# A change to a kernel

A Trainium2 kernel in raw Bass. Each change is traced through the code before it is run; then its result is given, and at the end why.

## The inputs

From the reference program:

~~~python
kernel_name = 'mk_early_fusion_d1_tok_img2048_r4_1f2298'
~~~

The reference program's inputs, by name, type and shape:

~~~text
x: float32 [8, 256, 64, 2]
txt: float32 [8, 128, 512]
L0_tok_log_dt: float32 [256]
L0_tok_log_w_real: float32 [256, 64]
L0_tok_w_imag: float32 [256, 64]
L0_attn_W_to_kv: float32 [128, 512]
L0_attn_W_compress: float32 [64, 128]
L0_attn_ln_gamma: float32 [64]
L0_attn_ln_beta: float32 [64]
L0_attn_W_q_comp: float32 [64, 64]
L0_attn_W_kv_comp: float32 [128, 64]
L0_attn_W_comp2lat: float32 [128, 64]
L0_attn_W_out_res: float32 [512, 128]
L0_attn_b_out_res: float32 [512]
L0_ffn_gate_weight: float32 [8, 512]
L0_ffn_gate_w: float32 [8, 352, 512]
L0_ffn_up_w: float32 [8, 352, 512]
L0_ffn_down_w: float32 [8, 512, 352]
L0_ffn_sh_gate_w: float32 [704, 512]
L0_ffn_sh_up_w: float32 [704, 512]
L0_ffn_sh_down_w: float32 [512, 704]
~~~

## The kernel

This version passes the check below. Parts that the changes do not touch are left out, as marked.

~~~python
from contextlib import ExitStack
import concourse.bass as bass
import numpy as np
from concourse import mybir
F32 = mybir.dt.float32
I32 = mybir.dt.int32
U32 = mybir.dt.uint32
F16 = mybir.dt.float16
BF16 = mybir.dt.bfloat16
ALU = mybir.AluOpType
ACT = mybir.ActivationFunctionType
AX = mybir.AxisListType
P = 128
B, H, N, D = 8, 256, 64, 512
TXT = 128
S = H + TXT
# ... lines 17 to 19 left out
DC = 64
E, EG = 8, 4
F = 352
KC = D // P
FCH = [0, P, F - P]
BLK = 2 * KC * F + len(FCH) * D
# ... lines 26 to 28 left out
HALF = N
PW, AW = 64, 8
HC = 32
NCHUNK = H // HC
# ... lines 33 to 37 left out
WORK = 8784
# ... lines 39 to 46 left out
MCH = 11
GCH, UCH = 6, 5
# ... lines 49 to 52 left out
for b in range(1, B):
    UNITS[SH_UNITS * b - 3:SH_UNITS * b + 1] = [(b, 0)] + [(b - 1, u) for u in range(MCH, SH_UNITS)]
# ... lines 55 to 60 left out
class Steps:
    def __init__(self, sem, names, looped=False):
        self.sem, self.names, self.looped, self.done = sem, list(names), looped, 0
        assert len(set(self.names)) == len(self.names)
    def at(self, name, i=0):
        n = self.names.index(name) + 1
        if not self.looped:
            return n
        return (i + 1) * len(self.names) + n
# ... lines 70 to 73 left out
    def now(self, name):
        assert self.names[self.done % len(self.names)] == name, (name, self.names[self.done % len(self.names)])
        self.done += 1
        return self.sem
def columns(items):
    cols, at = {}, 0
    for name, width in items:
# ... lines 81 to 84 left out
ROPE, NROPE = columns([("cos", S), ("sin", S), ("mask", P)])
# ... lines 86 to 101 left out
def fill(cols, n, values):
    t = np.zeros((P, n), np.float32)
    for name, value in values.items():
# ... lines 105 to 110 left out
def rope_table():
    dim = np.arange(0, DC, 2, dtype=np.float32) / np.float32(DC)
    inv = np.float32(1.0) / np.power(np.float32(10000.0), dim, dtype=np.float32)
# ... lines 114 to 116 left out
    table = fill(ROPE, NROPE, {"cos": np.concatenate([cos] * 4), "sin": np.concatenate([-sin, sin, -sin, sin])})
    halves = np.concatenate([np.where(np.arange(P)[None, :] > p, NEG, 0.0), np.eye(P)], axis=1).astype(np.float32)
    at = ROPE["mask"][0]
    table[:, at:at + P] = np.ascontiguousarray((halves.view(np.uint32) >> 16).astype(np.uint16)).view(np.float32)
    return table
# ... lines 122 to 133 left out
def build(nc, a):
    with ExitStack() as ctx:
        def sb(name, shape, dt=F32):
            return ctx.enter_context(nc.sbuf_tensor(name, shape, dt))
        def sem(name):
            return ctx.enter_context(nc.semaphore(name))
        def steps(name, names, looped=False):
            return Steps(sem(name), names, looped)
        big = sb("big", [P, NB * BLK])
        work = sb("work", [P, WORK])
# ... lines 144 to 146 left out
        PS = ctx.enter_context(nc.psum_tensor("PS", [P, 8, 512], F32))
        def cut(tile, at, *dims):
            n = int(np.prod(dims))
            v = tile[:, at:at + n]
            if len(dims) == 1:
                return v
            names = "abcd"[:len(dims)]
            return v.rearrange(f"p ({' '.join(names)}) -> p {' '.join(names)}", **dict(zip(names, dims)))
# ... lines 155 to 161 left out
        htok = cut(big, HT0, NT, D)
        Q = H * AW
        Y = cut(big, 0, B * AW, P)
        G3 = 3 * Q
        COS, U, V = cut(big, 4 * Q, G3), cut(big, 7 * Q, Q), cut(big, 8 * Q, Q)
        R2 = 9 * Q + NPAR + NROPE
        SIN = cut(big, R2, G3)
        ZR, WR, B1 = (COS[:, k * Q:(k + 1) * Q] for k in range(3))
        ZI, WI_, B2 = (SIN[:, k * Q:(k + 1) * Q] for k in range(3))
        P2, G1, G2 = ([cut(big, R2 + (3 + 2 * k + u) * Q, Q) for u in range(2)] for k in range(3))
# ... lines 172 to 183 stand in the diff
        PAR0 = 9 * Q
        par, rope = cut(big, PAR0, NPAR), cut(big, PAR0 + NPAR, NROPE)
        WB = cut(big, NB * BLK - AW * DC, AW, DC)
        TXT_T0 = cut(big, XT1_AT, AW, P)
        assert XT1_AT + AW * P <= NB * BLK - AW * DC and HT0 + 22 * D >= R2 + 9 * Q
# ... lines 189 to 199 left out
        set_v = steps("set_v", [
            "xk", "xk2", "xf", "xf2", "xbits", "xnum", "xden", "xrec", "xe", "x", "rho", "rho8", "rho64", "s", "k", "k2", "s1", "s2", "s3", "r", "r2"]
            + [f"{x}{k}" for k in "zw" for x in ("n", "m", "f")]
            + ["a2", "b2", "m2", "im2", "den", "rden", "em", "sh2", "emsh", "t2", "er", "t3", "ei", "p1", "p2", "p3", "Dr", "p4", "p5", "p6", "Di",
               "al0", "al1", "be0", "be1"]
            + [f"{x}{g}" for g in GROUPS for x in ("kt",)]
            + ["A1", "A2", "B1", "U", "B2", "V"] + [f"{x}{g}" for g in range(2) for x in ("sin", "cos")])
        set_a = steps("set_a", ["ew", "xt", "th", "mag_zw", "mag_b", "sh", "ch"] + [f"t{g}" for g in GROUPS]
                      + [f"{x}{g}" for g in GROUPS for x in ("sin", "abs", "cos")])
        FIRSTS = ("cos_zw", "sin_zw", "b1_re", "b1_im", "b2_re", "b2_im")
        set_g = steps("set_g", [f"first_{x}" for x in FIRSTS] + ["wsum", "cos2", "sin2"])
# ... lines 211 to 223 stand in the diff
        tr_v = steps("tr_v", [f"bank{k}" for k in range(0, 2 * B, 2)])
        tr_a = steps("tr_a", [f"bank{k}" for k in range(1, 2 * B, 2)])
        XK, XF, XTH, XBITS = (cut(work, k * H, H) for k in (4, 6, 8, 9))
        BASE, RHOB = cut(work, 12 * H, 3 * H), cut(work, 16 * H, 3 * H)
        DT, EW, WI, S_, KS, TH, SH, CH, RZ, RW, RHO, R, X1, X2 = (
            SA[0], SA[1], SA[2], SA[3], SA[4], SA[5], SA[6], SA[7], BASE[:, 0:H], BASE[:, H:2 * H], RHOB[:, 2 * H:3 * H], BASE[:, 2 * H:3 * H], SA[8], SA[9])
        X3, X4, X5 = SA[10], SA[11], SA[15]
        AL, BE = SH, CH
        assert 19 * H <= 16 * H + 2 * Q
        def tok_sync(sp):
            sp.dma_start(cut(work, 0, 2 * H), a["dt_w"]).then_inc(s_dt, 16)
# ... lines 235 to 242 left out
            sp.wait_ge(set_v.sem, set_v.at("V"))
            sp.dma_start(htok[:, 22:24, :], a["txt"][:, 0:2, :]).then_inc(s_txt[0], 16)
            sp.dma_start(TXT_T0.rearrange("p a t -> p (a t)"), a["txt_T"][:, 0:AW * P]).then_inc(s_txt_T[0], 16)
            sp.wait_ge(tok_p.sem, tok_p.at(f"mm{NCHUNK - 1}b"))
            sp.dma_start(TXT_T1[:, 0].rearrange("p a t -> p (a t)"), a["txt_T"][:, AW * P:2 * AW * P]).then_inc(s_txt_T[1], 16)
            sp.dma_start(htok[:, 6:12:3, :], a["txt"][:, 2:4, :]).then_inc(s_txt[1], 16)
            sp.wait_ge(cm_p.sem, cm_p.at("c0"))
            sp.dma_start(TXT_T1[:, 1:3].rearrange("p k a t -> p (k a t)"), a["txt_T"][:, 2 * AW * P:]).then_inc(s_txt_T[2], 16)
            sp.dma_start(htok[:, 12:22:3, :], a["txt"][:, 4:8, :]).then_inc(s_txt[2], 16)
        def by_8(x):
            return x.rearrange("p (h a) -> p h a", a=AW)
        def powers(x):
            return by_8(x)[:, :, 1:AW]
        def group(x, g):
            return x[:, g * Q:(g + 1) * Q]
        def firsts_done(eng):
            eng.wait_ge(set_g.sem, set_g.at(f"first_{FIRSTS[-1]}"))
        def tok_scalar(act):
# ... lines 261 to 267 left out
            for j in range(1, AW):
                last = act.activation(MAG_ZW[:, :, j - 1], RHOB[:, 0:2 * H], ACT.Exp, scale=float(j))
            last.then_inc(set_a.now("mag_zw"), 1)
            for j in range(1, AW):
# ... lines 272 to 278 left out
            for g in GROUPS:
                for j in range(1, AW):
# ... lines 281 to 283 left out
                    else:
                        last = act.activation(out.bitcast(I32), (RZ, RW)[g], ACT.Copy, scale=float(j) * TURN_STEPS)
# ... lines 286 to 295 left out
            act.wait_ge(set_g.sem, set_g.at("wsum"))
            for x, part, mean in (("kv", pc("to_kv"), ec("centre_kv")), ("c", pc("compress_T"), ec("centre_c"))):
                act.activation(part, part, ACT.Copy, accum_out=mean).then_inc(wb_a.now(x + "_sum"), 1)
                act.wait_ge(wb_a.sem, wb_a.at(x + "_sum"))
                act.activation(mean, mean, ACT.Copy, scale=-1.0 / (D if x == "kv" else DC)).then_inc(wb_a.now(x + "_mean"), 1)
                act.wait_ge(wb_a.sem, wb_a.at(x + "_mean"))
# ... lines 302 to 313 stand in the diff
            tables(0)
            tables(1)
            load_norm(act, 0)
            load_norm(act, 1)
            for n in CHUNKS:
                if n + 2 < NCHUNK:
                    tables(n + 2)
                for x in range(2):
                    act.wait_ge(tok_p.sem, tok_p.at(f"mm{n}{'ab'[x]}"))
# ... lines 323 to 330 stand in the diff
                if n == NCHUNK - 2:
                    split(act, 0)
                    split(act, 1)
        def load_norm(act, q):
            if q >= 2:
                act.wait_ge(nm_square, q - 1)
            act.dma_start(stage_of(q % 2), a["shared"][:, q * SP_COLS:(q + 1) * SP_COLS]).then_inc(nm_load[q % 2], 16)
        def square_norm(act, q):
            act.wait_ge(nm_load[q % 2], 16 * (q // 2 + 1))
            act.activation(stage_of(q % 2), stage_of(q % 2), ACT.Square, accum_out=NORM[:, q:q + 1]).then_inc(nm_square, 1)
            if q + 2 < MCH:
                load_norm(act, q + 2)
# ... lines 343 to 347 left out
            return PS[:, 4 + k % 4, :].rearrange("p (a t b) -> p t a b", a=4, t=2)
        def hc(x):
            return x.rearrange("p (h c) -> p h c", c=B)
        def grid(x):
            return x.rearrange("p (h c a) -> p h c a", c=8, a=8)
        def slow(x, n, h0, h1):
# ... lines 354 to 359 stand in the diff
            for name, out, value in zip(FIRSTS, (cos_zw, sin_zw, b1[0:HALF], b1[HALF:P], b2[0:HALF], b2[HALF:P]),
                                        (1.0, 0.0, 1.0, 0.0, 0.0, 1.0)):
                pool.memset(out, value).then_inc(set_g.now(f"first_{name}"), 1)
                pool.wait_ge(set_g.sem, set_g.at(f"first_{name}"))
            pool.wait_ge(s_par, 16)
            pool.wait_ge(set_v.sem, set_v.at("m2"))
            pool.tensor_tensor(pc("out_res_T"), pc("to_kv"), pc("out_res_T"), ALU.add).then_inc(set_g.now("wsum"), 1)
            pool.wait_ge(set_v.sem, set_v.at("V"))
            pool.wait_ge(set_a.sem, set_a.at("cos2"))
            pool.tensor_tensor(powers(B1), powers(B1), powers(MAG_B), ALU.mult).then_inc(set_g.now("cos2"), 1)
# ... lines 370 to 383 stand in the diff
            v = nc.vector
            def own():
                dve.wait_ge(set_v.sem, set_v.last())
            act_done = lambda name: dve.wait_ge(set_a.sem, set_a.at(name))
            dve.wait_ge(s_dt, 16)
# ... lines 389 to 410 left out
            v.tensor_scalar(RHOB[:, H:2 * H], RHO, 8.0, None, ALU.mult).then_inc(set_v.now("rho8"), 1)
            v.tensor_scalar(RHOB[:, 0:H], RHO, 64.0, None, ALU.mult).then_inc(set_v.now("rho64"), 1)
# ... lines 413 to 418 left out
            for n, c in enumerate((C1, C2, C3)):
# ... lines 420 to 457 left out
            v.tensor_tensor(X1, X3, WI, ALU.mult).then_inc(set_v.now("p1"), 1)
            v.tensor_tensor(X5, X2, EW, ALU.mult).then_inc(set_v.now("p2"), 1)
# ... lines 460 to 483 left out
            over = lambda x: x.unsqueeze(2).broadcast_to([P, H, B])
            v.tensor_tensor(hc(U), hc(CR), over(AL), ALU.mult).then_inc(set_v.now("A1"), 1)
            v.tensor_tensor(hc(V), hc(CR), over(BE), ALU.mult).then_inc(set_v.now("A2"), 1)
            own()
            v.tensor_tensor(hc(CR), hc(CI), over(BE), ALU.mult).then_inc(set_v.now("B1"), 1)
            own()
            v.tensor_tensor(U, U, CR, ALU.add).then_inc(set_v.now("U"), 1)
            v.tensor_tensor(hc(CI), hc(CI), over(AL), ALU.mult).then_inc(set_v.now("B2"), 1)
            own()
            v.tensor_tensor(V, V, CI, ALU.subtract).then_inc(set_v.now("V"), 1)
            act_done("mag_zw")
            for g in range(2):
                sin, cos, mag = powers(group(SIN, g)), powers(group(COS, g)), MAG_ZW[:, g * H:(g + 1) * H, :]
                act_done(f"cos{g}")
                v.tensor_tensor(sin, sin, mag, ALU.mult).then_inc(set_v.now(f"sin{g}"), 1)
# ... lines 499 to 519 stand in the diff
                for half in range(2):
                    mm = pe.matmul(PS[HALF * half:HALF * (half + 1), 7, part * DC:(part + 1) * DC],
                                   pc("to_kv")[:, part * DC:(part + 1) * DC], pc("compress_T"), start=True, stop=True)
            mm.then_inc(wb_p.now("wb"), 1)
            pe.wait_ge(s_late, 16)
            pe.wait_ge(wb_a.sem, wb_a.at("wb"))
            pe.wait_ge(set_v.sem, set_v.at("cos1"))
            keep_warm(pe, 9)
            for n in CHUNKS:
                u = n % 2
# ... lines 530 to 549 stand in the diff
            if k >= 4:
                t = tr_v if k % 2 == 0 else tr_a
                pe.wait_ge(t.sem, t.at(f"bank{k - 4}"))
            for x in range(4):
                mm = pe.transpose(PS[:, 4 + k % 4, x * P:(x + 1) * P], Y[:, 4 * k + x, :], ident)
            mm.then_inc(tr_p.now(f"bank{k}"), 1)
# ... lines 556 to 560 left out
        def alloc(*dims, dt=F32):
            at = area[0]
            area[0] += int(np.prod(dims))
            assert area[0] <= PAR0 or at >= R2 and area[0] <= HT0
            return cut(big, at, *dims)
        CH_T, QR = alloc(S), alloc(S)
        area[0] = R2
        CN = alloc(PAIRS, 3, 2 * DC)
        KROT, TQ, TK, VS, OT = alloc(S), alloc(S), alloc(S), alloc(3, P), alloc(S)
        CSQ = alloc(2 * 6, DC)
        WO = alloc(D)
        PR = [alloc(6 * P) for _ in range(2)]
# ... lines 573 to 575 left out
        RX = [cut(big, k * D, D) for k in range(3)]
        XS = [cut(big, (3 + k) * D, D).bitcast(F16) for k in range(3)]
# ... lines 578 to 581 left out
        def small(*dims):
            at = st_at[0]
            st_at[0] += int(np.prod(dims))
            return cut(work, at, *dims)
        ST, MV, RS, VT, CVAR, CRS = small(NT, 6), small(NT, 2), small(NT), small(NT), small(NT), small(NT)
        NMAX, NMS, SUM, RSUM = small(2, 3), small(2, 3), small(2, 3), small(2, 3)
        NORM, NB_MAX, KSC, OSC = small(MCH), small(6), small(1), small(1)
# ... lines 589 to 612 left out
        AC = [small(F).bitcast(F16) for _ in range(2)]
# ... lines 614 to 617 left out
        assert st_at[0] <= WORK
        EXPC = cut(work, sc_at, SLOT_TILES, E)
        X = [cut(big, HT0 + slot_of(0, 2) * D + u * D, D) for u in range(4)]
        XT = [XT[0], cut(work, x_at, D), cut(big, XT1_AT + 2 * D, D), XT[1]]
        assert HT0 + slot_of(0, 2) * D + 2 * D == XT1_AT
# ... lines 623 to 625 left out
        XT_SH = [x_turned(work, ro_at), x_turned(big, XT1_AT)]
        look_at = R2 + D + -(R2 + D) % 8
        XT_LOOK = [x_turned(big, look_at + u * 3 * D) for u in range(2)]
        assert (SHARED_BLOCK + 3) * BLK <= look_at and look_at + 6 * D <= (SHARED_BLOCK + 4) * BLK
        A_HIGH, A_LOW = (cut(work, ro_at + 3 * D + k * GCH * S // 2, GCH * S // 2).bitcast(F16).rearrange("p (m x) -> p m x", m=GCH) for k in range(2))
        SG_SH = [cut(work, ro_at + 3 * D + GCH * S, S), cut(work, x_at + PIECE, S)]
        assert ro_at + 3 * D + GCH * S + S <= st_at[0] and PIECE + S <= 2 * D
        TXT_T1 = cut(work, ro_at, 3, AW, P)
        STAGE = [STAGE0, cut(work, x_at, PIECE)]
        STAGE_SHARED = STAGE + [cut(work, ro_at + 3 * AW * P + k * PIECE, PIECE) for k in range(2)]
        STAGE_LATE = STAGE + [cut(big, BLK - (2 - k) * PIECE, PIECE) for k in range(2)] + [cut(work, ro_at + k * PIECE, PIECE) for k in range(2)]
        STAGE_LATE.append(cut(big, HT0 + slot_of(0, 2) * D, PIECE))
        assert 3 * AW * P + 2 * PIECE <= 3 * D + GCH * S + S and 6 * D + 2 * PIECE <= BLK and PIECES == 8 and 2 * PIECE <= 3 * D
# ... lines 639 to 648 left out
        cm_p = steps("cm_p", ["c0", "c1", "wo", "c2", "c3"])
        cm_a = steps("cm_a", ["cn0", "cn1", "wo", "cn2", "cn3"])
        SPREAD = ["d", "d2", "ve", "vo", "eps"]
        LN_PAIRS = ((0, 1), (1, 2), (2, PAIRS))
        ln_v = steps("ln_v", [x for g, (p0, p1) in enumerate(LN_PAIRS) for x in (
            [f"st{p}_{w}" for p in range(p0, p1) for w in W6] + [f"{x}_{g}" for x in SPREAD + ["sq", "cv"]]
            + [f"vc{p}" for p in range(p0, p1)] + [f"chn_{g}"])])
        ln_g = steps("ln_g", ["crs_0"] + [f"hb0_{w}" for w in W6] + ["crs_1"] + [f"hb1_{w}" for w in W6] + ["crs_2"]
                     + [f"hb{p}_{w}" for p in range(2, PAIRS) for w in W6])
        at_p = steps("at_p", [f"{x}{i}" for i in range(PAIRS) for x in (
            ["ct", "q", "qr", "k", "v", "kr", "sc0_", "sc1_", "pt0_", "pt1_", "ptb", "O0_", "O1_"] + [f"out{w}_" for w in OUT_ORDER])])
        at_a = steps("at_a", [f"{x}{i}" for i in range(PAIRS) for x in (
            ["chT", "vs"] + [f"exp{bt}{t}_" for bt in range(2) for t in (1, 2, 0)] + ["pt0_", "pt1_", "oT"])])
        at_v = steps("at_v", [f"{x}{i}" for i in range(PAIRS) for x in (
            ["q1", "q2", "q", "k1", "k2", "k", "mx01_", "mx02_", "mx00_", "nms0_", "mx11_", "mx12_", "mx10_", "nms1_", "rsum", "ptb"])])
        oa_v = steps("oa_v", [f"h{w}_{i}" for i in range(PAIRS) for w in OUT_ORDER])
        os_v = steps("os_v", [f"st{w}_{i}" for i in range(PAIRS) for w in W6])
# ... lines 666 to 673 left out
        C_BANK = (0, 4, 4, 6)
        def compress(pe, p):
            pe.wait_ge(s_txt_T[min(p, 2)], 16)
            for j in range(3):
                for part in range(AW):
                    for half in range(2):
# ... lines 680 to 684 left out
                        mm = pe.matmul(PS[:, C_BANK[p] + half, j * DC:(j + 1) * DC], x, WB[rows, part, :], start=(part == 0), stop=(part == AW - 1))
            mm.then_inc(cm_p.now(f"c{p}"), 1)
        def turn_tensor_prologue(pe):
            pe.wait_ge(wb_a.sem, wb_a.at("wb"))
# ... lines 689 to 700 left out
        def copy_turned(act, k):
            act.wait_ge(tr_p.sem, tr_p.at(f"bank{k}"))
            act.activation(tr_out(k), tr_in(k), ACT.Copy).then_inc(tr_a.now(f"bank{k}"), 1)
# ... lines 704 to 738 left out
        def squares(dve, g, p0, p1):
            v, at = nc.vector, slice(p0 * 6, p1 * 6)
            cn, sq = cn_groups(p0, p1), CSQ[:, 0:6 * (p1 - p0), :]
            dve.wait_ge(cm_a.sem, cm_a.at(f"cn{p1 - 1}"))
# ... lines 743 to 750 left out
        def scale_c(dve, g, p0, p1):
            at = slice(p0 * 6, p1 * 6)
            dve.wait_ge(ln_g.sem, ln_g.at(f"crs_{g}"))
            cn = cn_groups(p0, p1)
            nc.vector.tensor_tensor(cn, cn, CRS[:, at].unsqueeze(2).broadcast_to([P, (p1 - p0) * 6, DC]), ALU.mult).then_inc(
# ... lines 756 to 768 left out
        def c_scale(pool, g, p0, p1):
            at = slice(p0 * 6, p1 * 6)
            pool.wait_ge(ln_v.sem, ln_v.at(f"vc{p1 - 1}"))
# ... lines 772 to 776 left out
        def gpsimd_prologue(pool):
# ... lines 778 to 782 left out
            pool.tensor_tensor(gate_T[:], gate_T[:], lc("w_scale").broadcast_to([P, KC * E]), ALU.mult).then_inc(s_gate16, 1)
# ... lines 784 to 802 left out
        for n in range(43, B * SH_UNITS):
            u = UNITS[n][1]
            if n < 86:
                count_here = 0 if u in UP_UNITS else 2 if u >= MCH else 1
# ... lines 807 to 809 left out
            else:
                count_here = 2 if n in (97, 98) else int(n < 97 or u in (2, 4, 5, 7, 9, MCH))
                LATE_COUNT[n] = min(count_here, len(LATE_PIECES) - PIECES - sum(LATE_COUNT))
        assert sum(LATE_COUNT) == len(LATE_PIECES) - PIECES
# ... lines 814 to 826 left out
        def piece_out(q, part):
            if q < SHARED_PIECES:
                at = 2 * SHARED0 + (part * SHARED_PIECES + q) * SP_COLS
                return WEIGHTS16[:, at:at + SP_COLS]
            block, k = piece_of(q)
            at = (2 * block + part) * BLK + k * PIECE
            return WEIGHTS16[:, at:at + PIECE]
        def place(q):
            if q < SHARED_PIECES:
                return q % 4 if q < MCH else q % 2
# ... lines 837 to 853 left out
        def load_piece(eng, q):
            if q < 2:
                eng.wait_ge(nm_square, MCH - q)
# ... lines 857 to 861 left out
            if q == 2:
                eng.wait_ge(tok_p.sem, tok_p.at(f"mm{NCHUNK - 1}b"))
            if PLACES[q] in (4, 5):
                eng.wait_ge(ff_p, after(6, MCH - 1))
            if PLACES[q] == 6:
                for b in range(2):
                    eng.wait_ge(s_out[b], 3 * 16)
            eng.dma_start(stage(q), piece_in(q)).then_inc(s_stage[PLACES[q]], 16)
# ... lines 870 to 876 stand in the diff
                act.wait_ge(ln_g.sem, ln_g.at(f"hb{PAIRS - 1}_5"))
            if q == FIRST_OF[6]:
                for b in range(2):
                    act.wait_ge(s_out[b], 3 * 16)
            if q == FIRST_OF[5]:
# ... lines 882 to 889 left out
                for b in range(4, 6):
                    act.wait_ge(s_out[b], 3 * 16)
            if q >= SHARED_PIECES and piece_of(q) == (8, 3):
                act.wait_ge(s_out[6], 3 * 16)
            act.activation(piece_out(q, 0), stage(q), ACT.Copy, scale=W_SCALE).then_inc(sp_high, 1)
# ... lines 895 to 901 stand in the diff
            pe.wait_ge(wb_a.sem, wb_a.at("wb"))
            pe.matmul(PS[:, 7, 0:MCH], lc("ones"), NORM, start=True, stop=True).then_inc(nb_p, 1)
        def bound(dve):
            v = nc.vector
            def own():
# ... lines 907 to 911 left out
            up = PS[:, 7, 1:MCH]
# ... lines 913 to 925 left out
        def moments(dve, i, h):
            v = nc.vector
            t0 = i * 6 + 3 * "ab".index(h)
            at = slice(t0, t0 + 3)
# ... lines 930 to 935 left out
        def deviation(pool, i, h):
            t0 = i * 6 + 3 * "ab".index(h)
            pool.wait_ge(xm_v.sem, xm_v.at(f"m_eps{i}{h}"))
            pool.tensor_tensor(RS[:, t0:t0 + 3], RS[:, t0:t0 + 3], lc("minus_half")[:, 0:3], ALU.pow).then_inc(xm_g.now(f"rs{i}{h}"), 1)
        def norm_row(dve, t):
            i, w = t // 6, t % 6
            dve.wait_ge(xm_g.sem, xm_g.at(f"rs{i}{'ab'[w // 3]}"))
# ... lines 943 to 946 left out
        def row_high(act, t):
# ... lines 948 to 950 left out
            act.activation(XS[t % 3][:, 0:D], RX[t % 3], ACT.Copy).then_inc(lg_high, 1)
# ... lines 952 to 962 left out
        def bank_free(pe, n):
# ... lines 964 to 971 left out
            if u >= MCH:
                pe.wait_ge(ff_add, b * 3 + u - MCH + 1)
# ... lines 974 to 977 left out
        def logits(pe, k, x):
            if k:
                pe.wait_ge(lg_read, k)
            for t in range(3):
                for c in range(KC):
                    g_high, g_low = (GATE16[:, (part * KC + c) * E:(part * KC + c + 1) * E] for part in range(2))
                    mm = passes(pe, PS[:, 7, t * E:(t + 1) * E], x[:, t, c, :], x[:, t, KC + c, :], g_high, g_low, c == 0, c == KC - 1)
            mm.then_inc(lg_logit, 1)
        def ffn_tensor(pe, n0, n1):
            for n in range(n0, n1):
# ... lines 988 to 990 left out
                if b == 0 and u < MCH:
# ... lines 992 to 994 left out
                if u < MCH:
                    for c in range(KC):
                        at = 2 * SHARED0 + (u * KC + c) * P
                        high, low = (WEIGHTS16[:, at + part * NSH * BLK:at + part * NSH * BLK + P] for part in range(2))
                        mm = passes(pe, PS[:, bank, 0:S].rearrange("p (t x) -> p t x", t=3), high, low,
                                    XT_SH[b % 2][:, :, c, :], XT_SH[b % 2][:, :, KC + c, :], c == 0, c == KC - 1)
                else:
                    t = u - MCH
                    for m in range(GCH):
                        if (b, t) == (0, 0):
                            low_done(pe, MCH + m)
# ... lines 1006 to 1008 left out
                        at = 2 * SHARED0 + MCH * SP_COLS + m * D
                        d_high, d_low = (WEIGHTS16[:, at + part * NSH * BLK:at + part * NSH * BLK + D] for part in range(2))
# ... lines 1011 to 1013 left out
                        else:
                            mm = passes(pe, PS[:, bank, :], a_high, a_low, d_high, d_low, m == 0, m == GCH - 1)
                mm.then_inc(ff_p, 1)
        def rows_of(m):
            return slice(P // 2, P) if m == HALF_M else slice(0, P)
        def ffn_scalar(act, n0, n1):
            for n in range(n0, n1):
# ... lines 1021 to 1033 left out
                if u in UP_UNITS:
# ... lines 1035 to 1039 left out
                    act.activation(A_HIGH[rows_of(m), m, :], SG_SH[g % 2][rows_of(m), :], ACT.Copy).then_inc(ff_hi, 1)
# ... lines 1041 to 1078 left out
        def q_tensor(pe, i):
# ... lines 1080 to 1082 left out
            for blk in range(3):
                mm = pe.transpose(PS[:, 3, blk * P:(blk + 1) * P], CN[:, i, blk, :], ident)
            mm.then_inc(at_p.now(f"ct{i}"), 1)
        def qkv_tensor(pe, i):
# ... lines 1087 to 1093 left out
            for blk in range(3):
                mm = pe.matmul(PS[:, 3, blk * P:(blk + 1) * P], CH_T[:, blk * P:(blk + 1) * P], pc("v"), start=True, stop=True)
            mm.then_inc(at_p.now(f"v{i}"), 1)
            pe.wait_ge(at_v.sem, at_v.at(f"q1{i}"))
            pe.matmul(PS[:, 0, 0:S], pc("k_rot"), CH_T, start=True, stop=True).then_inc(at_p.now(f"kr{i}"), 1)
        def scores_tensor(pe, i):
# ... lines 1100 to 1102 left out
            for tb in (2, 0, 1):
                for bt in range(2):
                    half = slice(DC * bt, DC * (bt + 1))
                    pe.matmul(score(bt, tb), QR[half, tb * P:(tb + 1) * P], KROT[half, 0:(tb + 1) * P], start=(tb > 0), stop=False)
            for bt in range(2):
                for tb in (2, 0, 1):
                    mm = pe.matmul(score(bt, tb)[:, tb * P:(tb + 1) * P], one, mask, start=False, stop=(tb < 2))
                mm.then_inc(at_p.now(f"sc{bt}_{i}"), 1)
        PAIR_BLOCKS = [(sb, tb) for sb in range(3) for tb in range(sb, 3)]
        def turn_probs(pe, i, bt):
            pe.wait_ge(at_a.sem, at_a.at(f"exp{bt}0_{i}"))
            for n in range(4):
                sb, tb = PAIR_BLOCKS[n]
                at = P_AT[tb] + sb * P
                mm = pe.transpose(PS[:, bt, n * P:(n + 1) * P], PR[bt][:, at:at + P], ident)
            mm.then_inc(at_p.now(f"pt{bt}_{i}"), 1)
            if bt == 1:
                for other in range(2):
                    for n in range(4, 6):
                        sb, tb = PAIR_BLOCKS[n]
                        at = P_AT[tb] + sb * P
                        mm = pe.transpose(PS[:, 2, (2 * other + n - 4) * P:(2 * other + n - 3) * P], PR[other][:, at:at + P], ident)
                mm.then_inc(at_p.now(f"ptb{i}"), 1)
        def values_tensor(pe, i):
            pe.wait_ge(at_a.sem, at_a.at(f"pt1_{i}"))
            pe.wait_ge(at_v.sem, at_v.at(f"ptb{i}"))
            for sb in range(3):
                for bt in range(2):
                    mm = pe.matmul(PS[DC * bt:DC * (bt + 1), 3, sb * P:S], VS[:, sb, DC * bt:DC * (bt + 1)],
                                   PT[bt][:, T_AT[sb]:T_AT[sb] + (3 - sb) * P], start=(sb == 0), stop=(sb == 2))
                    if sb == 2:
                        mm.then_inc(at_p.now(f"O{bt}_{i}"), 1)
        def out_tensor(pe, i, tbs=range(3)):
# ... lines 1136 to 1139 left out
            for tb in tbs:
# ... lines 1141 to 1143 left out
                for bt in range(2):
                    half, w = slice(DC * bt, DC * (bt + 1)), 3 * bt + tb
                    pe.matmul(PS[:, OUT_BANK[w], :], OT[half, tb * P:(tb + 1) * P], WO[half, :], start=True, stop=True).then_inc(
# ... lines 1147 to 1519 left out
        def v_scalar(act, i):
            act.wait_ge(at_p.sem, at_p.at(f"v{i}"))
            act.activation(VS, PS[:, 3, 0:S].rearrange("p (a b) -> p a b", a=3), ACT.Copy).then_inc(at_a.now(f"vs{i}"), 1)
# ... lines 1523 to 1529 left out
        def probs_scalar(act, i, bt):
            act.wait_ge(at_p.sem, at_p.at(f"pt{bt}_{i}"))
            act.activation(PT[bt][:, 0:4 * P], PS[:, bt, :], ACT.Copy).then_inc(at_a.now(f"pt{bt}_{i}"), 1)
        def out_scalar(act, i):
            act.wait_ge(at_p.sem, at_p.at(f"O1_{i}"))
            act.activation(OT, PS[:, 3, 0:S], ACT.Copy).then_inc(at_a.now(f"oT{i}"), 1)
# ... lines 1536 to 1549 left out
        def attn_scalar(act):
# ... lines 1551 to 1570 left out
            act.activation(WO, PS[:, 7, :], ACT.Copy).then_inc(cm_a.now("wo"), 1)
# ... lines 1572 to 1655 left out
        def attn_sync(sp):
# ... lines 1657 to 1669 left out
            def load_turned(b):
                if b >= 2:
                    sp.wait_ge(ff_p, after(b - 2, MCH - 1))
# ... lines 1673 to 1705 left out
        def turn_rows(sp, t):
# ... lines 1707 to 1710 left out
            if t == 2:
                sp.wait_ge(ff_p, after(B - 1, MCH - 1))
# ... lines 1713 to 1737 left out
        def pick(key, values, n, rank, best, sel, tmp):
# ... lines 1739 to 1743 left out
            nc.vector.tensor_tensor(tmp, tmp, lc(rank).unsqueeze(1).broadcast_to([P, NT, n]), ALU.mult).then_inc(did("rk_" + key), 1)
# ... lines 1745 to 1780 left out
            nc.vector.tensor_copy(MS.rearrange("p t e -> p (t e)"), PS[:, 7, 0:NT * E]).then_inc(did("before"), 1)
# ... lines 1782 to 1796 left out
        def route_slots():
# ... lines 1798 to 1800 left out
            nc.vector.tensor_tensor(INCL, INCL, BASE.unsqueeze(2).broadcast_to([P, E, NT]), ALU.add).then_inc(did("exclb"), 1)
# ... lines 1802 to 1825 left out
        def route_offsets():
            own()
            nc.vector.tensor_tensor(EXPC[0:1], lc("slot_tile")[0:1].unsqueeze(2).broadcast_to([1, SLOT_TILES, E]),
                            TINCL[0:1].unsqueeze(1).broadcast_to([1, SLOT_TILES, E]), ALU.is_ge).then_inc(did("cmp"), 1)
# ... lines 1830 to 1882 left out
        GB, UB, TBK, OB = (1, 2), (3, 4), 5, (6, 7)
        big16 = big[:].bitcast(F16)
        def moe_tensor(pe, m, offset, x_sem, between=None):
# ... lines 1886 to 1890 left out
            def product(i, c, k, wo):
                bank, done = ((GB[c % 2], m.gate), (UB[c % 2], m.up))[k]
                x = XT16[c % 4]
                for ch in range(KC):
                    at = (k * KC + ch) * F
                    mm = passes(PS[:, bank, 0:F], x[:, ch * P:(ch + 1) * P], x[:, (KC + ch) * P:(KC + ch + 1) * P],
                                wo(at, F, P), wo(BLK + at, F, P), ch == 0, ch == KC - 1)
                mm.then_inc(done, 1)
            def turn_a(i, c):
# ... lines 1900 to 1903 left out
                for part in range(2):
                    for j, at in enumerate(FCH):
                        to = (part * len(FCH) + j) * P
                        mm = pe.transpose(PS[:, TBK, :].bitcast(F16)[:, to:to + P], AC[u][:, part * F + at:part * F + at + P], ident16)
                mm.then_inc(m.aturn, 1)
            def down(i, c):
# ... lines 1910 to 1914 left out
                for j in range(len(FCH)):
                    at = 2 * KC * F + j * D
                    high, low = (AT[u][:, (part * len(FCH) + j) * P:(part * len(FCH) + j + 1) * P] for part in range(2))
                    mm = passes(PS[:, OB[u], :], high, low, wo(at, D, P), wo(BLK + at, D, P), j == 0, j == len(FCH) - 1)
                mm.then_inc(m.down, 1)
# ... lines 1920 to 1935 left out
        def moe_scalar(act, m, split=None):
            nb = m.nb
            def copy_a(i, c):
# ... lines 1939 to 1941 left out
                act.activation(AT[c % 2], PS[:, TBK, :].bitcast(F16)[:, 0:2 * len(FCH) * P], ACT.Copy).then_inc(m.acopy, 1)
            def high(i, c):
# ... lines 1944 to 1947 left out
                act.activation(AC[u][:, 0:F], SG[u], ACT.Copy, scale=ARC[:, u:u + 1]).then_inc(m.high, 1)
# ... lines 1949 to 2004 left out
        def routed_gpsimd(pool):
# ... lines 2006 to 2041 left out
            pool.wait_ge(ff_p, after(B - 1, MCH - 1))
# ... lines 2043 to 2062 left out
        def nine_scalar(act, i, c):
# ... lines 2064 to 2067 left out
            if 0 <= k < PIECES:
                act.wait_ge(s_nine[k % 4], 16 * (k // 4 + 1))
                at = 2 * LAST_BLOCK * BLK + k * PIECE
                act.activation(big16[:, at:at + PIECE], big[:, SHARED0 + k * PIECE:SHARED0 + (k + 1) * PIECE], ACT.Copy, scale=W_SCALE).then_inc(nine_high, 1)
# ... lines 2072 to 2116 left out
def layouts(x):
# ... lines 2118 to 2131 left out
    def shared_block():
        gate, up, down = (x[f"L0_ffn_sh_{k}_w"] for k in ("gate", "up", "down"))
        half = np.concatenate([gate[UCH * P:], up[UCH * P:]], 0)
# ... lines 2135 to 2176 left out
~~~

## The check

Each version is built for the chip and then run in the instruction-level simulator with its race detector on. The run must end, and the outputs must be finite and agree with the reference within bounds. A version can fail by a data race, a semaphore race, a deadlock, NaN or inf, wrong values, a read of memory that it has not written, or a refusal by the build. The simulator fills memory that was never written with NaN and refuses most reads of bytes that still belong to an earlier tile.

## Change 1, to the kernel above

~~~diff
--- before.py
+++ after.py
@@ -172,12 +172,14 @@
         TURN, KT = cut(big, R2 + 3 * Q, G3), cut(big, R2 + 6 * Q, G3)
         MAG_B, CR, CI = cut(big, 0, Q), cut(big, 3 * Q, Q), cut(big, R2 + 9 * Q, Q)
         MAG_ZW = PS.rearrange("p b x -> p (b x)")[:, 0:2 * H * (AW - 1)].rearrange("p (h a) -> p h a", a=AW - 1)
-        WARM = 7
-        assert 2 * H * (AW - 1) <= WARM * 512
+        WARM, WB_BANK, WI_BANK = 3, 7, (6, 7)
+        assert 2 * H * (AW - 1) <= WB_BANK * 512
         assert R2 + 10 * Q <= NB * BLK
         SA = [cut(work, k * H, H) for k in range(16)]
         P1 = [cut(work, 16 * H + u * Q, Q) for u in range(2)]
         assert Q == HC * PW
+        HQ, PB_AT = Q // 2, 528
+        PB1, PB2 = ([x[u][:, HQ:Q] for u in range(2)] + [cut(work, PB_AT + k * HQ, HQ)] for k, x in enumerate((P1, P2)))
         s_early, s_dt, s_w, s_c, s_late, s_par, s_rope, s_gate = (
             sem(n) for n in ("s_early", "s_dt", "s_w", "s_c", "s_late", "s_par", "s_rope", "s_gate"))
         s_txt, s_txt_T = [sem(f"s_txt{k}") for k in range(3)], [sem(f"s_txt_T{k}") for k in range(3)]
@@ -211,13 +213,14 @@
         wb_a = steps("wb_a", ["kv_sum", "kv_mean", "kv", "c_sum", "c_mean", "c", "wb"])
         wb_p = steps("wb_p", ["wb"])
         CHUNKS = range(NCHUNK)
-        def pieces(n):
-            return (("a", 0, HC // 2), ("b", HC // 2, HC)) if n == 0 else (("", 0, HC),)
-        def end_of(n):
-            return f"{n}{pieces(n)[-1][0]}"
-        tok_v = steps("tok_v", [f"{x}_{n}{k}" for n in CHUNKS for k, _, _ in pieces(n) for x in (("P1", "P2", "G1") if n % 2 == 0 else ("P1", "G1"))])
-        tok_g = steps("tok_g", [f"{x}_{n}{k}" for n in CHUNKS for k, _, _ in pieces(n) for x in (("G2",) if n % 2 == 0 else ("P2", "G2"))])
-        tok_t = steps("tok_t", [f"{x}_{n}" for n in CHUNKS for x in (("zw", "wi") if n % 2 == 0 else ("zw",))])
+        s_sum = [sem(f"s_sum{r}") for r in range(3)]
+        def summed(n):
+            return 16 * (n // 3 + (n % 3 > 0))
+        ahead_b = lambda n: [f"{x}_{n + 1}b" for x in ("P1", "P2")] if n + 1 < NCHUNK else []
+        tok_v = steps("tok_v", [f"{x}_0{k}" for k in "ab" for x in ("P1", "P2", "G1")] + ahead_b(0) + [
+            name for n in CHUNKS[1:] for name in [f"P1_{n}a", f"G1_{n}a"] + ahead_b(n) + [f"G1_{n}b"]])
+        tok_g = steps("tok_g", ["G2_0a", "G2_0b"] + [f"{x}_{n}{k}" for n in CHUNKS[1:] for x, k in (("P2", "a"), ("G2", "a"), ("G2", "b"))])
+        tok_t = steps("tok_t", [f"{x}_{n}" for n in CHUNKS for x in ("zw", "wi")])
         tok_e = steps("tok_e", [f"ev{n}{x}" for n in CHUNKS for x in "ab"])
         tok_p = steps("tok_p", [f"mm{n}{x}" for n in CHUNKS for x in "ab"])
         tr_p = steps("tr_p", [f"bank{k}" for k in range(2 * B)])
@@ -302,12 +305,13 @@
                 act.activation(part, part, ACT.Identity, bias=mean).then_inc(wb_a.now(x), 1)
             def tables(n):
                 if n >= 2:
-                    act.wait_ge(tok_v.sem, tok_v.at(f"G1_{end_of(n - 2)}"))
+                    act.wait_ge(tok_v.sem, tok_v.at(f"G1_{n - 2}b"))
                 act.activation(PS[:, 4 + n % 2, :].rearrange("p (g x) -> p g x", g=2),
                                COS.rearrange("p (g x) -> p g x", g=3)[:, 0:2, n * HC * 8:(n + 1) * HC * 8], ACT.Copy).then_inc(
                     tok_t.now(f"zw_{n}"), 1)
-                if n % 2 == 0:
-                    act.activation(PS[:, 6, 0:HC * 8], WI_[:, n * HC * 8:(n + 1) * HC * 8], ACT.Copy).then_inc(tok_t.now(f"wi_{n}"), 1)
+                if n == 1:
+                    act.wait_ge(wb_a.sem, wb_a.at("wb"))
+                act.activation(PS[:, WI_BANK[n % 2], 0:HC * 8], WI_[:, n * HC * 8:(n + 1) * HC * 8], ACT.Copy).then_inc(tok_t.now(f"wi_{n}"), 1)
             act.wait_ge(wb_p.sem, wb_p.at("wb"))
             act.activation(WB, PS[:, 7, :].rearrange("p (a d) -> p a d", a=AW), ACT.Copy).then_inc(wb_a.now("wb"), 1)
             act.wait_ge(set_v.sem, set_v.at("cos1"))
@@ -323,8 +327,9 @@
                     act.activation(Y[:, :, n * 16 + x * 8:n * 16 + x * 8 + 8],
                                    PS[:, 2 * (n % 2) + x, :].rearrange("p (h c) -> p c h", h=8), ACT.Copy).then_inc(
                         tok_e.now(f"ev{n}{'ab'[x]}"), 1)
-                for q in range(2 * n, min(2 * n + 2, MCH)):
-                    square_norm(act, q)
+                    if x == 0:
+                        for q in range(2 * n, min(2 * n + 2, MCH)):
+                            square_norm(act, q)
                 if n == NCHUNK - 3:
                     load_piece(act, 0)
                     load_piece(act, 1)
@@ -354,6 +359,8 @@
             return by_8(x)[:, n * HC + h0:n * HC + h1, :].unsqueeze(3).broadcast_to([P, h1 - h0, 8, 8])
         def fast(x, n, h0, h1):
             return by_8(x)[:, n * HC + h0:n * HC + h1, :].unsqueeze(2).broadcast_to([P, h1 - h0, 8, 8])
+        RANGE = {"a": (0, HC // 2), "b": (HC // 2, HC)}
+        HALVES = {k: slice(*r) for k, r in RANGE.items()}
         def tok_gpsimd(pool):
             cos_zw, sin_zw = (by_8(x[:, 0:2 * Q])[:, :, 0] for x in (COS, SIN))
             b1, b2 = (by_8(x)[:, :, 0] for x in (B1, B2))
@@ -370,14 +377,27 @@
             pool.tensor_tensor(powers(B2), powers(B2), powers(MAG_B), ALU.mult).then_inc(set_g.now("sin2"), 1)
             pool.wait_ge(set_v.sem, set_v.at("cos1"))
             pool.wait_ge(set_g.sem, set_g.at("sin2"))
-            for n in CHUNKS:
-                u = n % 2
+            def part(x, n, k):
+                return grid(x[n % 2])[:, HALVES[k]]
+            def g2(n, k):
                 if n >= 2:
-                    pool.wait_ge(tok_p.sem, tok_p.at(f"mm{n - 2}b"))
-                for k, h0, h1 in pieces(n):
-                    if u == 1:
-                        pool.tensor_tensor(grid(P2[u])[:, h0:h1], slow(WI_, n, h0, h1), fast(B2, n, h0, h1), ALU.mult).then_inc(tok_g.now(f"P2_{n}{k}"), 1)
-                    pool.tensor_tensor(grid(G2[u])[:, h0:h1], slow(V, n, h0, h1), fast(ZI, n, h0, h1), ALU.mult).then_inc(tok_g.now(f"G2_{n}{k}"), 1)
+                    pool.wait_ge(tok_p.sem, tok_p.at(f"mm{n - 2}{k}"))
+                pool.tensor_tensor(part(G2, n, k), slow(V, n, *RANGE[k]), fast(ZI, n, *RANGE[k]), ALU.mult).then_inc(tok_g.now(f"G2_{n}{k}"), 1)
+            def sum_b(n):
+                pool.wait_ge(tok_v.sem, tok_v.at(f"P2_{n}b"))
+                pool.dma_start(PB1[n % 3], PB2[n % 3], accum_op=ALU.add).then_inc(s_sum[n % 3], 16)
+            g2(0, "a")
+            g2(0, "b")
+            for n in CHUNKS[1:]:
+                if n >= 2:
+                    pool.wait_ge(tok_p.sem, tok_p.at(f"mm{n - 2}a"))
+                pool.tensor_tensor(part(P2, n, "a"), slow(WI_, n, *RANGE["a"]), fast(B2, n, *RANGE["a"]), ALU.mult).then_inc(tok_g.now(f"P2_{n}a"), 1)
+                g2(n, "a")
+                if n == 1:
+                    sum_b(1)
+                g2(n, "b")
+                if n + 1 < NCHUNK:
+                    sum_b(n + 1)
         def table(bank, at, h0, h1):
             return PS[:, bank, at:at + HC * 8].rearrange("p (h a) -> p h a", a=8)[:, h0:h1]
         def tok_vector(dve):
@@ -499,21 +519,39 @@
                 v.tensor_tensor(cos, cos, mag, ALU.mult).then_inc(set_v.now(f"cos{g}"), 1)
             own()
             dve.wait_ge(set_g.sem, set_g.at("sin2"))
-            for n in CHUNKS:
-                u = n % 2
+            to = [P, HC // 2, 8, 8]
+            def p1(n, k, out):
+                v.tensor_tensor(out, table(4 + n % 2, HC * 8, *RANGE[k]).unsqueeze(3).broadcast_to(to), fast(B1, n, *RANGE[k]), ALU.mult).then_inc(
+                    tok_v.now(f"P1_{n}{k}"), 1)
+            def p2(n, k, out):
+                dve.wait_ge(tok_t.sem, tok_t.at(f"wi_{n}"))
+                v.tensor_tensor(out, table(WI_BANK[n % 2], 0, *RANGE[k]).unsqueeze(3).broadcast_to(to), fast(B2, n, *RANGE[k]), ALU.mult).then_inc(
+                    tok_v.now(f"P2_{n}{k}"), 1)
+            def g1(n, k):
                 if n >= 2:
-                    dve.wait_ge(tok_p.sem, tok_p.at(f"mm{n - 2}b"))
+                    dve.wait_ge(tok_p.sem, tok_p.at(f"mm{n - 2}{k}"))
+                v.tensor_tensor(grid(G1[n % 2])[:, HALVES[k]], slow(U, n, *RANGE[k]), table(4 + n % 2, 0, *RANGE[k]).unsqueeze(2).broadcast_to(to),
+                                ALU.mult).then_inc(tok_v.now(f"G1_{n}{k}"), 1)
+            def powers_b(n):
+                if n >= 3:
+                    dve.wait_ge(tok_p.sem, tok_p.at(f"mm{n - 3}b"))
                 dve.wait_ge(tok_t.sem, tok_t.at(f"zw_{n}"))
-                for k, h0, h1 in pieces(n):
-                    to = [P, h1 - h0, 8, 8]
-                    v.tensor_tensor(grid(P1[u])[:, h0:h1], table(4 + u, HC * 8, h0, h1).unsqueeze(3).broadcast_to(to), fast(B1, n, h0, h1), ALU.mult).then_inc(
-                        tok_v.now(f"P1_{n}{k}"), 1)
-                    if u == 0:
-                        dve.wait_ge(tok_t.sem, tok_t.at(f"wi_{n}"))
-                        v.tensor_tensor(grid(P2[u])[:, h0:h1], table(6, 0, h0, h1).unsqueeze(3).broadcast_to(to), fast(B2, n, h0, h1), ALU.mult).then_inc(
-                            tok_v.now(f"P2_{n}{k}"), 1)
-                    v.tensor_tensor(grid(G1[u])[:, h0:h1], slow(U, n, h0, h1), table(4 + u, 0, h0, h1).unsqueeze(2).broadcast_to(to), ALU.mult).then_inc(
-                        tok_v.now(f"G1_{n}{k}"), 1)
+                p1(n, "b", grid(PB1[n % 3]))
+                p2(n, "b", grid(PB2[n % 3]))
+            dve.wait_ge(tok_t.sem, tok_t.at("zw_0"))
+            for k in "ab":
+                p1(0, k, grid(P1[0])[:, HALVES[k]])
+                p2(0, k, grid(P2[0])[:, HALVES[k]])
+                g1(0, k)
+            powers_b(1)
+            for n in CHUNKS[1:]:
+                if n >= 2:
+                    dve.wait_ge(tok_p.sem, tok_p.at(f"mm{n - 2}a"))
+                p1(n, "a", grid(P1[n % 2])[:, HALVES["a"]])
+                g1(n, "a")
+                if n + 1 < NCHUNK:
+                    powers_b(n + 1)
+                g1(n, "b")
         def tok_tensor(pe):
             pe.wait_ge(wb_a.sem, wb_a.at("c"))
             for part in range(AW):
@@ -530,20 +568,22 @@
                 if n == NCHUNK - 1:
                     norms(pe)
                 for x in range(2):
-                    if x < len(pieces(n)):
-                        k = pieces(n)[x][0]
-                        pe.wait_ge(tok_v.sem, tok_v.at(f"G1_{n}{k}"))
-                        pe.wait_ge(tok_g.sem, tok_g.at(f"G2_{n}{k}"))
+                    k = "ab"[x]
+                    pe.wait_ge(tok_v.sem, tok_v.at(f"G1_{n}{k}"))
+                    pe.wait_ge(tok_g.sem, tok_g.at(f"G2_{n}{k}"))
+                    if n and x:
+                        pe.wait_ge(s_sum[n % 3], summed(n))
                     if n >= 2:
-                        pe.wait_ge(tok_e.sem, tok_e.at(f"ev{n - 2}{'ab'[x]}"))
+                        pe.wait_ge(tok_e.sem, tok_e.at(f"ev{n - 2}{k}"))
+                    powers_of = [PB1[n % 3], PB2[n % 3]] if x else [P1[u][:, 0:HQ], P2[u][:, 0:HQ]]
+                    products = [(power, coeff[u][:, x * HQ:(x + 1) * HQ]) for power in (powers_of[:1] if n and x else powers_of) for coeff in (G1, G2)]
                     for hr in range(8):
-                        for k in range(4):
+                        for m, (power, coeff) in enumerate(products):
                             for half in range(2):
-                                h = x * 16 + half * 8 + hr
+                                h = half * 8 + hr
                                 out = PS[HALF * half:HALF * (half + 1), 2 * u + x, hr * 64:(hr + 1) * 64]
-                                power, coeff = (P1, P2)[k // 2][u], (G1, G2)[k % 2][u]
                                 mm = pe.matmul(out, power[:, h * PW:(h + 1) * PW], coeff[:, h * 64:(h + 1) * 64],
-                                               start=(k == 0), stop=(k == 3))
+                                               start=(m == 0), stop=(m == len(products) - 1))
                     mm.then_inc(tok_p.now(f"mm{n}{'ab'[x]}"), 1)
             pe.wait_ge(tok_e.sem, tok_e.at(f"ev{NCHUNK - 1}b"))
         def turn_y(pe, k):
@@ -870,7 +910,7 @@
         def split(act, q):
             act.wait_ge(s_stage[PLACES[q]], 16 * PLACES[:q + 1].count(PLACES[q]))
             if q == 0:
-                act.wait_ge(tok_v.sem, tok_v.at("P1_2"))
+                act.wait_ge(tok_v.sem, tok_v.at("P1_2a"))
             if q == FIRST_OF[4]:
                 act.wait_ge(at_p.sem, at_p.at(f"out5_{PAIRS - 1}"))
                 act.wait_ge(os_v.sem, os_v.at(f"st5_{PAIRS - 1}"))
@@ -895,7 +935,7 @@
         def split_low(dve, q):
             dve.wait_ge(sp_high, q + 1)
             if q == 0:
-                dve.wait_ge(tok_g.sem, tok_g.at("G2_4"))
+                dve.wait_ge(tok_g.sem, tok_g.at("G2_4b"))
             nc.vector.scalar_tensor_tensor(piece_out(q, 1), stage(q), W_SCALE, piece_out(q, 0), ALU.mult, ALU.subtract).then_inc(sp_low, 1)
         def norms(pe):
             pe.wait_ge(nm_square, MCH)
~~~

### Trace

1. The hunks in order.
- `WARM` goes from 7 to 3; new `WB_BANK`=7, `WI_BANK`=(6,7).
- `HQ`=1024, `PB_AT`=528; `PB1`, `PB2` each get three slots.
- New `s_sum[0..2]` and `summed`; new name lists for `tok_v`, `tok_g`, `tok_t`.
- `tables`: the `wi` copy runs for every n, odd n into bank 7; a wait on `wb` at n=1.
- `square_norm` moves between the two evacuations.
- `RANGE`, `HALVES`.
- `tok_gpsimd`: half-chunk products and an accumulating DMA `PB1 += PB2`.
- `tok_vector`: half-chunk products, "b" powers one chunk ahead.
- `tok_tensor`: half-wide operands, only two products for n≥1, x=1.
- `split`, `split_low`: renamed steps.

2. Slots. Q=2048, NCHUNK=8. `P1[u]` is `work[4096+2048u : +2048]`. `PB1[0]`=`work[5120:6144]`, `PB1[1]`=`work[7168:8192]`, `PB1[2]`=`work[528:1552]` (k=0), `PB2[2]`=`work[1552:2576]` (k=1). `PB2[0]`, `PB2[1]` are the upper halves of `P2[u]` in `big`. For n=0, `grid(P1[0])[:, HALVES["b"]]` is columns 1024..2047 of `P1[0]`, which is `PB1[0]`, so the matmul at n=0, x=1 reads what `p1(0,"b")` and `p2(0,"b")` wrote.

3. Does `work[528:2576]` hold live data? It covers `SA[2]`..`SA[10]`, among them `AL, BE = SH, CH` at 1536..2047. Those are last read on VectorE at steps `A1`..`B2`, before `own()` ahead of the chunk loop. The first write is `powers_b(2)`, later on the same engine. The `small` tiles start at `st_at`, whose start is left out; 528 fits ST..OSC (24·6+24·2+4·24+24+11+6+2=331 for NT=24) plus a few more, so `NORM`, written by `square_norm` during the loop, lies below if `st_at` starts near 0. The places of `stage_of`, `STAGE0` and `x_at` are left out. `TXT_T1` is loaded only after `mm7b`, which closes that user.

4. Step names. VectorE issues P1_0a, P2_0a, G1_0a, P1_0b, P2_0b, G1_0b, P1_1b, P2_1b, then per n: P1_na, G1_na, P1_(n+1)b, P2_(n+1)b, G1_nb. This equals the `tok_v` list. GpSimd issues G2_0a, G2_0b, then P2_na, G2_na, G2_nb, equal to `tok_g`. `tok_t` has zw and wi for every n. `P1_2a` and `G2_4b` exist. The assert in `now` holds.

5. `summed(n)` against the increments. `sum_b` runs for n=1..7. `s_sum[1]` gets n=1,4,7; `summed` gives 16, 32, 48. `s_sum[2]` gets 2,5; 16, 32. `s_sum[0]` gets 3,6; `summed(3)`=16, `summed(6)`=32. All match. Can two DMAs share one semaphore in flight? `sum_b(n+3)` waits `P2_(n+3)b`, behind `mm{n}b`, behind the wait on `summed(n)`. One DMA at a time per semaphore.

6. Accumulating DMA. It is issued from GpSimd, and the Trainium skill, DMA: Bandwidth & Descriptors, allows accumulate only there. It waits `P2_nb`, whose count comes after `P1_nb`, so both operands are written. The only other accesses are the matmuls (after `s_sum`) and the rewrite in `powers_b(n+3)`, which waits `mm{n}b`. For n=3 that wait is `mm0b`, the reader of slot 0. The sum P1·G1+P1·G2+P2·G1+P2·G2 equals (P1+P2)·G1+(P1+P2)·G2, so values differ only by rounding.

7. "a" halves. `P1_na`, `P2_na`, `G1_nk`, `G2_nk` are rewritten after `mm{n-2}a` or `mm{n-2}k`. TensorE waits `G1_nk`, which follows `P1_na`, and `G2_nk`, which follows `P2_na`. At n=0, `G1_0k` follows `P2_0k`. The index h=half·8+hr reaches 15·64+64=1024 within the half slices. `p1(n,"a")` lost its own wait on `zw_n`; `powers_b(n)` waited on it earlier on that engine.

8. Tables on banks 4..7. `tables(n)` waits `G1_(n-2)b`, which comes after every read of bank 4+n%2 and `WI_BANK[n%2]` for chunk n-2. While ScalarE writes banks for n, VectorE reads those of n-1, the other parity; `powers_b(n)` waits `zw_n` and `wi_n`. `p1(n,"b")` reads bank 4+n%2 while `wi_n` is written to bank 6 or 7, a different bank. The `wi_1` write to bank 7 waits `wb`, the copy that read it. `MAG_ZW` spans 3584 columns, banks 0..6, and is done at `cos1`.

9. Deadlock? ScalarE: tables(n+2) needs G1_nb, then ev_n needs mm_n. VectorE in trip n: `powers_b(n+1)` needs mm(n-2)b and wi_(n+1), which needs G1_(n-1)b and ev_(n-2). GpSimd `sum_b(n+1)` needs P2_(n+1)b. TensorE mm_nb needs `sum_b(n)` and ev_(n-2). All point backward. No cycle among printed waits.

10. `keep_warm` now uses bank 3 if it indexes by `WARM`; its body is left out. It runs after `cos1`, the last read of `MAG_ZW`; the next user of bank 3 is mm1b on TensorE with `start=True`, and ScalarE reads it only after mm1b. That order holds.

11. Bank 7 and `norms(pe)`. `norms` writes `PS[:, 7, 0:MCH]` at the head of trip n=7 on TensorE. Bank 7 now also holds `wi_n` for odd n: `wi_7` is written by ScalarE and read by VectorE in `p2(7,"b")`, columns 0..255, rows h 16..31 meaning columns 128..255. Is `norms` ordered after `P2_7b`? Before it, TensorE at n=6, x=1 waits `G1_6b`. In trip n=6 VectorE issues `powers_b(7)` and then `g1(6,"b")`, so the count for `G1_6b` exceeds that for `P2_7b`. The read is done, and `wi_7` was written before it. No later table goes to bank 7. `bound` reads it after `nb_p`, presumably by left-out lines. The suspicion closes on `pe.wait_ge(tok_v.sem, tok_v.at(f"G1_{n}{k}"))`.

12. `square_norm` move. It now runs after ev_na instead of ev_nb, on the same stage buffers with its own `nm_load` waits; q=10 is squared in n=5, so `norms` and `load_piece(act,0)` at n=5 still find `nm_square`=11. The risk is an overlap of `stage_of` with a buffer now used differently; `load_norm(0/1)` ran during the loop before, so the stages cannot lie on `P1`, `P2`, `G1`, `G2`. Only `work[528:2576]` is new, and the stage lines are left out.

13. `split(act,0)` and `split(act,1)` write weights into `big` at n=6. ScalarE has waited `mm6b`, hence `G1_6b` and `G2_6b`. Chunk 7 still reads U, V, B1, B2, WI_ and ZI, as in the earlier loop; the new early reads (P1_7b, P2_7b) only finish sooner. The PB slots in `big` are `P2` halves; `PB2[1]` is read by `sum_b(7)` before mm7b, inside the span in which `P2[1]` was live before. Later users gated on `mm7b` are ordered after that DMA through `s_sum[1]`≥48. `PB2[0]` is last read by `sum_b(6)`, before mm6b.

14. Weighing. Names, counts, slot reuse, bank 7 sharing and waits all close on printed lines. The riskiest new access is the `norms` matmul into bank 7 beside `p2(7,"b")`, closed by the `G1_6b` wait. The open points are the placement of `work[528:2576]` against the left-out stage and small tiles, and the body of `keep_warm`. The forecast is a pass.

Verdict before the run: it passes the check (chance of passing: 72 in 100).

### Result

The version passed the check. It also gave the right result on a Trainium2 chip.

## Why change 1 passed

A near version failed with a data race:

~~~text
PsumBankConflict: PSUM bank conflict (core 0): DVE READ(PS) and the earlier Activation WRITE(PS) both use PSUM bank 6, partitions 0-31, and nothing orders them: the earlier instruction is Activation instruction #60 and engine DVE is only synchronized with Activation instructions through #58.
Prior Instruction I-481 : ACT Activation out=[dt.float32@PS_set+3328:[[4096, 128], [1, 256]]] in=[dt.float32@big_set+24002:[[43520, 128], [1, 256]], 0, 1, 0] func=ActivationFunctionType.Copy  update:S[tok_t]++1
[cut]
~~~

From that version to this one:

~~~diff
--- before.py
+++ after.py
@@ -173,6 +173,6 @@
         MAG_B, CR, CI = cut(big, 0, Q), cut(big, 3 * Q, Q), cut(big, R2 + 9 * Q, Q)
         MAG_ZW = PS.rearrange("p b x -> p (b x)")[:, 0:2 * H * (AW - 1)].rearrange("p (h a) -> p h a", a=AW - 1)
-        WARM = 7
-        assert 2 * H * (AW - 1) <= WARM * 512
+        WARM, WB_BANK, WI_BANK = 3, 7, (6, 7)
+        assert 2 * H * (AW - 1) <= WB_BANK * 512
         assert R2 + 10 * Q <= NB * BLK
         SA = [cut(work, k * H, H) for k in range(16)]
@@ -310,6 +310,7 @@
                                COS.rearrange("p (g x) -> p g x", g=3)[:, 0:2, n * HC * 8:(n + 1) * HC * 8], ACT.Copy).then_inc(
                     tok_t.now(f"zw_{n}"), 1)
-                at = n % 2 * HC * 8
-                act.activation(PS[:, 6, at:at + HC * 8], WI_[:, n * HC * 8:(n + 1) * HC * 8], ACT.Copy).then_inc(tok_t.now(f"wi_{n}"), 1)
+                if n == 1:
+                    act.wait_ge(wb_a.sem, wb_a.at("wb"))
+                act.activation(PS[:, WI_BANK[n % 2], 0:HC * 8], WI_[:, n * HC * 8:(n + 1) * HC * 8], ACT.Copy).then_inc(tok_t.now(f"wi_{n}"), 1)
             act.wait_ge(wb_p.sem, wb_p.at("wb"))
             act.activation(WB, PS[:, 7, :].rearrange("p (a d) -> p a d", a=AW), ACT.Copy).then_inc(wb_a.now("wb"), 1)
@@ -525,5 +526,5 @@
             def p2(n, k, out):
                 dve.wait_ge(tok_t.sem, tok_t.at(f"wi_{n}"))
-                v.tensor_tensor(out, table(6, n % 2 * HC * 8, *RANGE[k]).unsqueeze(3).broadcast_to(to), fast(B2, n, *RANGE[k]), ALU.mult).then_inc(
+                v.tensor_tensor(out, table(WI_BANK[n % 2], 0, *RANGE[k]).unsqueeze(3).broadcast_to(to), fast(B2, n, *RANGE[k]), ALU.mult).then_inc(
                     tok_v.now(f"P2_{n}{k}"), 1)
             def g1(n, k):
~~~

The weakest place is the `wi` table, now copied into PSUM for every chunk. ScalarE issues `tables(0)` and `tables(1)` back to back, and `p2` waits only on `wi_{n}`. The near version put both parities into bank 6: `PS[:, 6, at:at + HC * 8]` with `at = n % 2 * HC * 8`, columns 0..255 and 256..511.

The message's write has output offset 3328 = 6·512 + 256, the odd half of bank 6. It is likely `wi_1`, unordered against the read in `p2(0, "a")`, which waits only for `wi_0`. The columns are disjoint. The rule comes from the Trainium skill, "PSUM — Partial Sum Buffer": two engines on one bank and quadrant collide even at different addresses. The message agrees. The kernel before the change also used bank 6, but only under `if n % 2 == 0`, after the wait on `G1_{end_of(n - 2)}`.

`PS[:, WI_BANK[n % 2], 0:HC * 8]` gives each parity its own bank, and the wait on `G1_{n - 2}b` orders reuse. Bank 7's other users are ordered as well. `act.wait_ge(wb_a.sem, wb_a.at("wb"))` puts `wi_1` after the `WB` copy. The `norms` matmul follows TensorE's wait on `G1_6b`, whose count follows `P2_7b`. `WARM` went from 7 to 3, likely to keep `keep_warm` off that bank (body left out; not run alone).

The trace in hindsight. Step 8 decided it: the `wi` write and the VectorE read sit in banks of opposite parity. Step 11 closed bank 7 against `norms`.

Steps 3, 10, 12 and the `bound` remark in step 11 rested on left-out lines (`st_at`, NT=24, `stage_of`, the body of `keep_warm`). Step 3 checked only VectorE readers of `work[528:2576]`. ScalarE's reads there are ordered by the `set_a` waits, such as `act_done(f"cos{g}")`. The simulator pass settles both open points of step 14 for the checker: no unordered overlap at `work[528:2576]`, no conflict from `keep_warm` with `WARM` at 3. The chip run also gave the right result.

To carry over. When a change makes ScalarE fill a PSUM table one chunk ahead while VectorE still reads the current one, check that the two copies lie in different banks (or quadrants), not merely different columns. Then trace every other user of the newly borrowed bank to a wait.
